# A change to a kernel

A Trainium2 kernel in raw Bass. Each change is traced through the code before it is run; then its result is given, and at the end why.

## The inputs

The reference program's inputs, by name, type and shape:

~~~text
x: float32 [2048, 256]
adj: int32 [2048, 2048]
L0_gnn_W: float32 [256, 256]
L1_gnn_W_nb: float32 [256, 256]
L1_gnn_b_nb: float32 [256]
L1_gnn_W_line: float32 [256, 256]
L1_gnn_b_line: float32 [256]
L2_gnn_W: float32 [256, 256]
L2_gnn_attn: float32 [512, 1]
L3_gnn_WQ: float32 [256, 256]
L3_gnn_WK: float32 [256, 256]
L3_gnn_WV: float32 [256, 256]
L3_gnn_we: float32 [1, 32]
L3_gnn_be: float32 [1]
~~~

## The kernel

This version passes the check below. Parts that the changes do not touch are left out, as marked.

~~~python
from contextlib import ExitStack
import numpy as np
import concourse.bass as bass
from concourse import mybir
ALU = mybir.AluOpType
ACT = mybir.ActivationFunctionType
F32 = mybir.dt.float32
F16 = mybir.dt.float16
BF16 = mybir.dt.bfloat16
F8 = mybir.dt.float8e4
U8 = mybir.dt.uint8
U16 = mybir.dt.uint16
I32 = mybir.dt.int32
U32 = mybir.dt.uint32
AX_X = mybir.AxisListType.X
ABSMAX = bass.bass_isa.ReduceOp.absmax
P = 128
N, D, H = 2048, 256, 8
DH = D // H
T = N // P
K = D // P
CH = 512
C = N // CH
TC = CH // P
NEIGHBORS = 64
EPS = 1e-5
L0_EPS = 1e-8
NEG = -(2.0 ** 120)
SCALING = float(DH) ** -0.5
H_UP = 2.0 ** 11
W_UP = 2.0 ** 13
G_DOWN = 2.0 ** -18
UNIT_UP = 2.0 ** 13
E_UP = 2.0 ** 14
UNIT_DOWN = 0.5 / UNIT_UP ** 2
ABOVE_ONE = 1.0 + 2.0 ** -23
TINY = 2.0 ** -40
LN2 = float(np.log(2.0))
W0, WNB, WLINE, W2, WQ, WK, WV, WS, WE = range(9)
A_M = 0
A_MT = A_M + T * N
A_SG, A_K4 = A_MT, A_MT + 2 * H * N
A_G = A_MT + 2 * T * N
A_R3 = A_G + T * 2 * (D + 2) * 2
A_UB = A_R3 + 2 * K * N * 2
A_XB = A_UB + 4 * N
A_F = A_XB + 4 * N
A_X = A_F + 24576
A_W = A_X + T * D * 4
A_D = A_W + 16384
A_END = A_D + 2048
def adjacency_net(nc, x, adj, weights, attn, b_nb, b_line, we, be, out, stop):
    with ExitStack() as ctx:
        def sb(name, shape, dt):
            return ctx.enter_context(nc.sbuf_tensor(name, shape, dt))
        def sem(name):
            return ctx.enter_context(nc.semaphore(name))
        arena = sb("arena", [P, A_END], U8)
        SIZE = {F32: 4, F16: 2, BF16: 2, F8: 1, U8: 1, U16: 2, I32: 4, U32: 4}
# ... lines 60 to 76 left out
        G = at(A_G, [T, 2, D + 2], F16)
# ... lines 78 to 85 left out
        hn = [at(A_F + 8192 + 4096 * b, [2, TC, D], F16) for b in range(2)]
        hT = [at(A_F + 16384 + 4096 * b, [2, K, CH], F16) for b in range(2)]
        ident = sb("ident", [P, P], BF16)
        ident16 = sb("ident16", [P, P], F16)
# ... lines 90 to 106 left out
        psum = ctx.enter_context(nc.psum_tensor("psum", [P, 8, CH], F32))
        def tp(b, dt=F16):
            return psum[:, 2 * b:2 * b + 2, :].rearrange("p a b -> p (a b)").bitcast(dt)
# ... lines 110 to 113 left out
        def stage_end(eng, k):
            eng.drain().then_inc(barrier_sem, 1)
            eng.wait_ge(barrier_sem, 5 * k)
# ... lines 117 to 129 left out
        def load_sync(sp):
            for i, w in enumerate(weights):
                sp.dma_start(wraw[:, i], w.rearrange("(k p) o -> p k o", p=P)).then_inc(w_ld, 16)
            a = attn.rearrange("(a d) o -> (o a) d", a=2)
# ... lines 134 to 163 left out
        def load_tensor(pe):
            pe.wait_ge(consts_ok, 3)
            pe.sem_inc(tp_ok, 2)
            with pe.Fori(0, T // 2) as i:
                for b in range(2):
                    pe.wait_ge(bb_ok, i * 2 + b + 3)
                    pe.wait_ge(mt_ok, i * 2 + b + 1)
                    for j in range(T):
                        last = pe.transpose(tp(b, BF16)[:, P * j:P * j + P], bb[b][:, P * j:P * j + P], ident[:])
                    last.then_inc(tp_ok, 1)
        def load_scalar(act):
            act.sem_inc(mt_ok, 2)
            with act.Fori(0, T // 2) as i:
                for b in range(2):
                    act.wait_ge(tp_ok, i * 2 + b + 3)
                    act.sem_inc(gate, 1)
                    act.activation(no_edge_T[:, :, bass.ds(i * 256 + b * P, P)],
                                   tp(b, BF16).rearrange("p (j i) -> p j i", j=T), ACT.Copy, scale=NEG
                                   ).then_inc(mt_ok, 1)
        def load_vector(dve):
            count = [0]
            def step(ins):
                count[0] += 1
                ins.then_inc(wp, 1)
                dve.wait_ge(wp, count[0])
# ... lines 189 to 243 left out
        class Front:
            def __init__(self, name):
                self.stats = sem(name + "_stats")
                self.h_ok = sem(name + "_h")
                self.split_ok = sem(name + "_split")
                self.turned = sem(name + "_turned")
                self.hT_ok = sem(name + "_hT")
                self.lin_ok = sem(name + "_linear")
                self.post_a = sem(name + "_post_act")
                self.post_v = sem(name + "_post_dve")
                self.a0, self.std_ok = sem(name + "_a"), sem(name + "_std")
# ... lines 255 to 269 left out
                def split(g):
                    dve.wait_ge(self.h_ok, TC * (g + 1))
                    if g >= 2:
                        dve.wait_ge(self.turned, g - 1)
                    dve.tensor_copy(hn[g % 2][:, 0], h32[g % 2]).then_inc(self.split_ok, 1)
                    dve.wait_ge(self.split_ok, 2 * g + 1)
                    dve.tensor_tensor(hn[g % 2][:, 1], h32[g % 2], hn[g % 2][:, 0], ALU.subtract
                                      ).then_inc(self.split_ok, 1)
# ... lines 278 to 284 left out
            def scalar(self, act):
# ... lines 286 to 288 left out
                def relu(g):
                    if g >= 2:
                        act.wait_ge(self.split_ok, 2 * (g - 1))
                    for t in range(TC):
                        i = TC * g + t
                        act.activation(h32[g % 2][:, t], xs[:, i], ACT.Relu, scale=r2[:, i:i + 1],
                                       bias=nbias[:, i:i + 1]).then_inc(self.h_ok, 1)
                def turn(g):
                    act.wait_ge(self.turned, g + 1)
                    if g >= 2:
                        act.wait_ge(self.lin_ok, g - 1)
                    act.activation(hT[g % 2].rearrange("p a b c -> p (a b c)"), tp(g % 2), ACT.Copy
                                   ).then_inc(self.hT_ok, 1)
                relu(0)
# ... lines 303 to 314 left out
                def turn(g):
                    pe.wait_ge(self.split_ok, 2 * g + 2)
                    if g >= 2:
                        pe.wait_ge(self.hT_ok, g - 1)
                    for hl in range(2):
                        for k in range(K):
                            for t in range(TC):
                                c = ((hl * K + k) * TC + t) * P
                                last = pe.transpose(tp(g % 2)[:, c:c + P], hn[g % 2][:, hl, t, P * k:P * k + P],
                                                    ident16[:])
                    last.then_inc(self.turned, 1)
                def lin(g):
                    pe.wait_ge(self.hT_ok, g + 1)
                    self.linear(pe, g).then_inc(self.lin_ok, 1)
# ... lines 329 to 336 left out
        TERMS = ((0, 0), (0, 1), (1, 0))
        def product(pe, dst, lhs, rhs):
            n = 0
            for a, b in TERMS:
                for k in range(K):
                    last = pe.matmul(dst, lhs(a, k), rhs(b, k), start=(n == 0), stop=(n == len(TERMS) * K - 1))
                    n += 1
            return last
        def lin_bank(t):
            return psum[:, 4 + t, :]
        def linear_rows(w, n, front):
            def linear(pe, g):
                if g >= 1:
                    pe.wait_ge(front().post_a, front().copies * g)
                    if front().adds_to_x:
                        pe.wait_ge(front().post_v, front().adds_to_x * g)
                for t in range(TC):
                    last = product(pe, lin_bank(t)[:, 0:n], lambda hl, k: hT[g % 2][:, hl, k, P * t:P * t + P],
                                   lambda hl, k: w[:, hl, k, 0:n])
                return last
            return linear
# ... lines 358 to 367 left out
        def l0_post_act(act, g):
            f = fronts[0]
            act.wait_ge(f.lin_ok, g + 1)
            act.activation(gf[:, TC * g:TC * g + TC], psum[:, 4:8, 0:D], ACT.Copy, scale=G_DOWN).then_inc(f.post_a, 1)
        def l0_post_dve(dve, g):
            f = fronts[0]
            dve.wait_ge(f.post_a, g + 1)
            i = TC * g
            dve.tensor_copy(G[:, i:i + TC, 0, 0:D], gf[:, i:i + TC]).then_inc(f.post_v, 1)
            dve.wait_ge(f.post_v, 2 * g + 1)
            dve.tensor_tensor(G[:, i:i + TC, 1, 0:D], gf[:, i:i + TC], G[:, i:i + TC, 0, 0:D], ALU.subtract
                              ).then_inc(f.post_v, 1)
        def l0_unit_vector(dve):
# ... lines 381 to 394 left out
            dve.wait_ge(l0n, T + 5)
            dve.tensor_scalar(bcol, acol, -0.5 * float(np.log(L0_EPS)), None, ALU.add).then_inc(l0n, 1)
            for g in range(C):
                b = g % 2
# ... lines 399 to 434 left out
        def l0_unit_scalar(act):
            act.wait_ge(l0n, T + 1)
            act.activation(std, veps, ACT.Sqrt).then_inc(l0n_a, 1)
            act.activation(bcol, veps, ACT.Ln).then_inc(l0n_a, 1)
            for g in range(C):
                act.wait_ge(l0b_t, g + 1)
                act.activation(WhnT[:, :, :, CH * g:CH * g + CH], tp(g % 2).rearrange("p (a b c) -> p a b c", a=2, b=K),
                               ACT.Copy).then_inc(l0b_a, 1)
            for g in range(C):
                act.wait_ge(l0u, g + 1)
                act.wait_ge(l0b_v, 6 * C)
                act.activation(u_b[:, CH * g:CH * g + CH], psum[:, 4 + g, :], ACT.Copy).then_inc(l0u_a, 1)
        den = [at(A_F + 2048 * b, [CH], F32) for b in range(2)]
        sim = [at(A_F + 4096 + 2048 * b, [CH], F32) for b in range(2)]
        num = [at(A_F + 8192 + 2048 * b, [CH], F32) for b in range(2)]
        num_hl = [at(A_F + 12288 + 2048 * b, [2, CH], F16) for b in range(3)]
        el_tmp = at(A_F + 18432, [D + 2], F32)
        el_tmp2 = at(A_F + 18432 + 1040, [D], F32)
        el_tmp3 = at(A_F + 18432 + 2064, [D], F32)
        class Attention:
            def __init__(self, name):
                self.scores = sem(name + "_scores")
                self.den = sem(name + "_den")
                self.rec = sem(name + "_rec")
                self.sim = sem(name + "_sim")
                self.num = sem(name + "_num")
                self.hi = sem(name + "_hi")
                self.lo = sem(name + "_lo")
                self.summed = sem(name + "_summed")
                self.taken = sem(name + "_taken")
                self.ep = sem(name + "_epilogue")
                self.ep_a = sem(name + "_elu")
        A0 = Attention("l0")
        S_BANK = (4, 5, 6)
        def av_step(pe, A, c, j):
            n = c * T + j
            pe.wait_ge(A.lo, n + 4)
            if j == 0:
                pe.wait_ge(A.taken, c + 1)
            e = num_hl[j % 3]
            for t in range(TC):
                o = psum[:, t, 0:D + 1]
                pe.matmul(o, e[:, 0, P * t:P * t + P], G[:, j, 0, 0:D + 1], start=(j == 0), stop=False)
                pe.matmul(o, e[:, 0, P * t:P * t + P], G[:, j, 1, 0:D + 1], start=False, stop=False)
                last = pe.matmul(o, e[:, 1, P * t:P * t + P], G[:, j, 0, 0:D + 1], start=False, stop=(j == T - 1))
            last.then_inc(A.summed, 1)
        def l0_tensor(pe):
            A = A0
            pe.sem_inc(A.scores, 3)
            pe.sem_inc(A.summed, 3)
            with pe.Fori(0, C) as c:
                def scores(j):
                    pe.wait_ge(A.sim, c * T + j + 1)
                    dst = psum[:, S_BANK[j % 3], :]
                    pe.matmul(dst, ident[:], no_edge_T[:, j, bass.ds(c * CH, CH)], start=True, stop=False)
                    m = 0
                    for a, b in TERMS:
                        for k in range(K):
                            m += 1
                            last = pe.matmul(dst, WhnT[:, a, k, P * j:P * j + P], WhnT[:, b, k, bass.ds(c * CH, CH)],
                                             start=False, stop=(m == 3 * K))
                    last.then_inc(A.scores, 1)
# ... lines 497 to 502 left out
        def l0_scalar(act):
            A = A0
# ... lines 505 to 507 left out
            with act.Fori(0, C) as c:
                def den_(j):
                    act.wait_ge(A.sim, c * T + j + 2)
                    act.sem_inc(gate, 1)
                    act.activation(den[j % 2], u_b[:, bass.ds(c * CH, CH)], ACT.Tanh, bias=bcol[:, j:j + 1]
                                   ).then_inc(A.den, 1)
                den_(0)
# ... lines 515 to 524 left out
        def l0_vector(dve):
            A = A0
# ... lines 527 to 531 left out
                def lo_(j):
                    n = c * T + j
                    dve.wait_ge(A.hi, n + 4)
                    dve.tensor_tensor(num_hl[j % 3][:, 1], num[j % 2], num_hl[j % 3][:, 0], ALU.subtract
                                      ).then_inc(A.lo, 1)
# ... lines 537 to 560 left out
        class Spread:
            def __init__(self, name):
                self.diag, self.out, self.kept = sem(name + "_diag"), sem(name + "_out"), sem(name + "_kept")
            def vector(self, dve, col):
                for g in range(C):
                    if g >= 1:
                        dve.wait_ge(self.out, g)
                    for t in range(TC):
                        i = TC * g + t
                        dve.tensor_scalar(diag[:, t], ident32[:], col(i), None, ALU.mult).then_inc(self.diag, 1)
            def tensor(self, pe):
                for g in range(C):
                    pe.wait_ge(self.diag, TC * (g + 1))
                    for t in range(TC):
                        last = pe.matmul(psum[:, 4 + g, P * t:P * t + P], ones32[:], diag[:, t], start=True,
                                         stop=True)
                    last.then_inc(self.out, 1)
            def scalar(self, act, dst):
                for g in range(C):
                    act.wait_ge(self.out, g + 1)
                    act.activation(dst[:, CH * g:CH * g + CH], psum[:, 4 + g, :], ACT.Copy).then_inc(self.kept, 1)
        diag = at(A_F + 16384, [TC, P], F32)
        gfb = [at(A_UB + 4096 * b, [TC, D], F32) for b in range(2)]
# ... lines 584 to 587 left out
        def l1_load(sp):
            sp.dma_start(b_rows[:, 0], b_nb.partition_broadcast(P)).then_inc(b_ld, 16)
            sp.dma_start(b_rows[:, 1], b_line.partition_broadcast(P)).then_inc(b_ld, 16)
        def split_post_act(i):
            def post(act, g):
                f = fronts[i]
                act.wait_ge(f.lin_ok, g + 1)
                if g >= 2:
                    act.wait_ge(f.post_v, f.per_v * (g - 1))
                act.activation(gfb[g % 2], psum[:, 4:8, 0:D], ACT.Copy, scale=G_DOWN).then_inc(f.post_a, 1)
                if i == 2:
                    act.activation(s12[:, TC * g:TC * g + TC, :], psum[:, 4:8, D:D + 2], ACT.Identity,
                                   scale=kL[:, WS:WS + 1]).then_inc(f.post_a, 1)
            return post
# ... lines 602 to 630 left out
        def l1_scalar(act):
            act.sem_inc(e_ok, 2)
            act.sem_inc(ktc_ok, 2)
            def edges(t, b, n):
                act.wait_ge(run_ok, n + 1)
                act.sem_inc(gate, 1)
                act.activation(edge[b], no_edge[:, bass.ds(t, 1), :].rearrange("p a j -> p (a j)"), ACT.Copy,
                               scale=-1.0, bias=1.0).then_inc(e_ok, 1)
            with act.Fori(0, T // 2) as i:
                for b in range(2):
                    edges(i * 2 + b, b, i * 2 + b)
                for b in range(2):
                    n = i * 2 + b
                    act.wait_ge(kt_ok, n + 3)
                    act.wait_ge(agg_ok, n + 1)
                    act.activation(keepT[b].rearrange("p j i -> p (j i)"), tp(b, BF16), ACT.Copy
                                   ).then_inc(ktc_ok, 1)
        def l1_vector(dve):
            dve.memset(cap, float(NEIGHBORS)).then_inc(l1_c, 1)
            for b in range(2):
                dve.memset(run[b][:, 0:1], 0.0).then_inc(l1_c, 1)
# ... lines 652 to 655 left out
                def count(b):
                    n = i * 2 + b
                    dve.wait_ge(e_ok, n + 3)
                    dve.wait_ge(keep_ok, n + 1)
                    dve.tensor_tensor_scan(run[b][:, 1:N + 1], edge[b], cap, 0.0, ALU.add, ALU.min
                                           ).then_inc(run_ok, 1)
                    dve.wait_ge(run_ok, n + 3)
# ... lines 663 to 686 left out
        def l1_pool(pool):
            pool.sem_inc(keep_ok, 2)
            with pool.Fori(0, T // 2) as i:
                for b in range(2):
                    n = i * 2 + b
                    pool.wait_ge(run_ok, n + 3)
                    pool.wait_ge(kt_ok, n + 1)
                    nc.gpsimd.tensor_tensor(keep[b], run[b][:, 1:N + 1], run[b][:, 0:N], ALU.subtract
                                            ).then_inc(keep_ok, 1)
        def l1_tensor(pe):
            pe.sem_inc(kt_ok, 2)
            pe.sem_inc(agg_ok, 2)
            with pe.Fori(0, T // 2) as i:
# ... lines 700 to 706 left out
                for b in range(2):
# ... lines 708 to 710 left out
                    for j in range(T):
                        for hl in range(2):
                            last = pe.matmul(psum[:, 4 + b, 0:D], keepT[b][:, j], G[:, j, hl, 0:D],
                                             start=(j == 0 and hl == 0), stop=(j == T - 1 and hl == 1))
                    last.then_inc(agg_ok, 1)
        s2_b = at(A_UB, [N], F32)
# ... lines 717 to 736 left out
            def step(ins):
                count[0] += 1
                ins.then_inc(l2p, 1)
                dve.wait_ge(l2p, count[0])
# ... lines 741 to 751 left out
        def l2_pre_tensor(pe):
            spread_s2.tensor(pe)
            pe.wait_ge(spread_s2.kept, C)
            for j in range(T):
                for hl in range(2):
                    last = pe.matmul(psum[:, 0, 0:D + 1], ones16[:], G[:, j, hl, 0:D + 1],
                                     start=(j == 0 and hl == 0), stop=(j == T - 1 and hl == 1))
            last.then_inc(cs_ok, 1)
            spread_a.tensor(pe)
            pe.wait_ge(spread_a.kept, C)
            spread_b.tensor(pe)
        def l2_pre_scalar(act):
            spread_s2.scalar(act, s2_b)
            for t in range(T):
                if t >= 2:
                    act.wait_ge(mx_ok, t - 1)
                act.activation(mneg[t % 2], no_edge[:, t], ACT.Copy, scale=NEG).then_inc(mneg_ok, 1)
            act.wait_ge(cs_ok, 1)
            act.activation(colsum[:, 0:D + 1], psum[:, 0, 0:D + 1], ACT.Copy).then_inc(csk_ok, 1)
            spread_a.scalar(act, a_b)
            spread_b.scalar(act, b_b)
        A2 = Attention("l2")
        def l2_tensor(pe):
            pe.sem_inc(A2.summed, 3)
            with pe.Fori(0, C) as c:
                for j in range(T):
                    av_step(pe, A2, c, j)
        def l2_scalar(act):
            A = A2
            for s in (A.den, A.num, A.hi):
                act.sem_inc(s, 3)
            with act.Fori(0, C) as c:
                def fifth(j):
                    act.wait_ge(A.rec, c * T + j + 2)
                    act.sem_inc(gate, 1)
                    act.activation(den[j % 2], b_b[:, bass.ds(c * CH, CH)], ACT.Identity, bias=s2fifth[:, j:j + 1]
                                   ).then_inc(A.den, 1)
                fifth(0)
                fifth(1)
                for j in range(T):
                    n = c * T + j
                    act.wait_ge(A.sim, n + 4)
                    act.wait_ge(A.lo, n + 2)
                    act.activation(num[j % 2], sim[j % 2], ACT.Exp).then_inc(A.num, 1)
                    act.wait_ge(A.num, n + 4)
                    act.wait_ge(A.summed, n + 1)
                    act.activation(num_hl[j % 3][:, 0], num[j % 2], ACT.Copy, scale=E_UP).then_inc(A.hi, 1)
                    if j + 2 < T:
                        fifth(j + 2)
                for t in range(TC):
                    act.wait_ge(A.ep, c * 7 * TC + t * 7 + 7)
                    act.activation(el_tmp3, el_tmp2, ACT.Exp).then_inc(A.ep_a, 1)
        def l2_vector(dve):
            A = A2
            for s in (A.rec, A.sim, A.lo):
                dve.sem_inc(s, 3)
            dve.sem_inc(A.taken, 1)
            dve.sem_inc(A.ep, 2)
            with dve.Fori(0, C) as c:
                def lo_(j):
                    n = c * T + j
                    dve.wait_ge(A.hi, n + 4)
                    dve.scalar_tensor_tensor(num_hl[j % 3][:, 1], num[j % 2], E_UP, num_hl[j % 3][:, 0], ALU.mult,
                                             ALU.subtract).then_inc(A.lo, 1)
                for j in range(T):
                    n = c * T + j
                    dve.wait_ge(A.den, n + 4)
                    dve.wait_ge(A.num, n + 2)
                    dve.scalar_tensor_tensor(sim[j % 2], a_b[:, bass.ds(c * CH, CH)], s12[:, j, 1:2], den[j % 2],
                                             ALU.add, ALU.max).then_inc(A.rec, 1)
                    dve.wait_ge(A.rec, n + 4)
                    dve.tensor_tensor(sim[j % 2], sim[j % 2],
                                      no_edge_T[:, j, bass.ds(c * CH, CH)], ALU.add
                                      ).then_inc(A.sim, 1)
                    if j >= 1:
                        lo_(j - 1)
                lo_(T - 1)
                dve.wait_ge(A.summed, c * T + T + 3)
                for t in range(TC):
                    o = psum[:, t, 0:D + 1]
                    k0 = c * 7 * TC + t * 7 + 2
                    i = c * TC + t
                    dve.wait_ge(A.ep, k0)
                    dve.scalar_tensor_tensor(el_tmp[:, 0:D + 1], colsum[:, 0:D + 1], empty[:, bass.ds(i, 1)], o,
                                             ALU.mult, ALU.add).then_inc(A.ep, 1)
                    dve.wait_ge(A.ep, k0 + 1)
                    dve.reciprocal(tiny[:, 0:1], el_tmp[:, D:D + 1]).then_inc(A.ep, 1)
                    dve.wait_ge(A.ep, k0 + 2)
                    dve.tensor_scalar(tiny[:, 1:2], tiny[:, 0:1], kG[:, W2:W2 + 1], None, ALU.mult).then_inc(A.ep, 1)
                    dve.wait_ge(A.ep, k0 + 3)
                    dve.tensor_scalar(el_tmp[:, 0:D], el_tmp[:, 0:D], tiny[:, 1:2], None, ALU.mult
                                      ).then_inc(A.ep, 1)
                    dve.wait_ge(A.ep, k0 + 4)
                    dve.tensor_scalar(el_tmp2, el_tmp[:, 0:D], 0.0, None, ALU.min).then_inc(A.ep, 1)
                    dve.wait_ge(A.ep, k0 + 5)
                    dve.scalar_tensor_tensor(el_tmp[:, 0:D], el_tmp[:, 0:D], 0.0, xs[:, bass.ds(i, 1), :].rearrange(
                        "p a d -> p (a d)"), ALU.max, ALU.add).then_inc(A.ep, 1)
                    dve.wait_ge(A.ep, k0 + 6)
                    dve.wait_ge(A.ep_a, i + 1)
                    dve.scalar_tensor_tensor(xs[:, bass.ds(i, 1), :].rearrange("p a d -> p (a d)"), el_tmp3, -1.0,
                                             el_tmp[:, 0:D], ALU.add, ALU.add).then_inc(A.ep, 1)
                dve.wait_ge(A.ep, c * 7 * TC + 7 * TC + 2)
                dve.sem_inc(A.taken, 1)
        q_c = at(A_SG, [K, 2, N], F16)
        k_c = at(A_SG + 16384, [K, 2, N], F16)
        q4 = at(A_R3, [H, N], F16)
        k4 = at(A_K4, [H, N], F16)
        q_lin = sem("f3_qk_linear")
        vf = zline
        def l3_linear(pe, g):
            f = fronts[3]
            if g >= 1:
                pe.wait_ge(f.post_a, 3 * g)
            for w, bank in ((wsq, 4), (wsk, 6)):
                for d in range(K):
                    last = product(pe, psum[:, bank + d, :], lambda hl, k: w[:, hl, k, P * d:P * d + P],
                                   lambda hl, k: hT[g % 2][:, hl, k])
            last.then_inc(q_lin, 1)
            pe.wait_ge(f.post_a, 3 * g + 1)
            for t in range(TC):
                last = product(pe, psum[:, 4 + t // 2, D * (t % 2):D * (t % 2) + D],
                               lambda hl, k: hT[g % 2][:, hl, k, P * t:P * t + P], lambda hl, k: wsv[:, hl, k])
            return last
        def l3_post_act(act, g):
            f = fronts[3]
            act.wait_ge(q_lin, g + 1)
            if g >= 1:
                act.wait_ge(f.post_v, 6 * g)
            act.activation(gfb[0].rearrange("p t d -> p (t d)"), psum[:, 4:6, :].rearrange("p a b -> p (a b)"),
                           ACT.Copy, scale=-G_DOWN).then_inc(f.post_a, 1)
            act.activation(gfb[1].rearrange("p t d -> p (t d)"), psum[:, 6:8, :].rearrange("p a b -> p (a b)"),
                           ACT.Identity, scale=sc[:, 5:6], bias=wec[:, 0:1]).then_inc(f.post_a, 1)
            act.wait_ge(f.lin_ok, g + 1)
            act.activation(vf.rearrange("p t d -> p (t d)"), psum[:, 4:6, :].rearrange("p a b -> p (a b)"),
                           ACT.Copy, scale=G_DOWN).then_inc(f.post_a, 1)
        def l3_post_dve(dve, g):
            f = fronts[3]
            r = TC * g
            for i, (src, dst) in enumerate((
                    (gfb[0].rearrange("p t d -> p (t d)").rearrange("p (a b) -> p a b", a=K),
                     lambda hl: q_c[:, :, hl, CH * g:CH * g + CH]),
                    (gfb[1].rearrange("p t d -> p (t d)").rearrange("p (a b) -> p a b", a=K),
                     lambda hl: k_c[:, :, hl, CH * g:CH * g + CH]),
                    (vf, lambda hl: G[:, r:r + TC, hl, 0:D]))):
                dve.wait_ge(f.post_a, 3 * g + i + 1)
                dve.tensor_copy(dst(0), src).then_inc(f.post_v, 1)
                dve.wait_ge(f.post_v, 6 * g + 2 * i + 1)
                dve.tensor_tensor(dst(1), src, dst(0), ALU.subtract).then_inc(f.post_v, 1)
        x_save = nc.dram_tensor("x_save", (N, D), F32, kind="Internal").ap().rearrange("(t p) d -> p t d", p=P)
        lay_ld, lay_late, xs_ld = sem("l3_rows_laid"), sem("l3_rows_laid_late"), sem("l3_x_saved")
        qk_dram = nc.dram_tensor("qk_rows", (2, K, 2, P, N), F16, kind="Internal").ap()
        qk_saved = sem("l3_qk_saved")
        def rows_of_heads(eng, dst, which, k, r, hl, cols, done):
            eng.dma_start(dst[DH * r:DH * r + DH, 4 * k:4 * k + 4, cols],
                          qk_dram[which, k, hl, :, cols].rearrange("(h p) c -> p h c", p=DH)).then_inc(done, 16)
        def l3_lay_sync(sp):
            for g in range(C):
                cols = slice(CH * g, CH * g + CH)
                for i, c in ((1, k_c), (0, q_c)):
                    sp.wait_ge(fronts[3].post_v, 6 * g + (2, 4)[i])
                    for k in range(K):
                        sp.dma_start(qk_dram[i, k, :, :, cols].rearrange("l p c -> p l c"), c[:, k, :, cols]
                                     ).then_inc(qk_saved, 16)
                sp.wait_ge(qk_saved, 16 * 4 * (g + 1))
                for r in range(4):
                    rows_of_heads(sp, q4, 0, 0, r, r // 2, cols, lay_ld)
                    for k in range(K):
                        rows_of_heads(sp, k4, 1, k, r, r % 2, cols, lay_ld)
                if g == 0:
                    sp.dma_start(x_save, xs).then_inc(xs_ld, 16)
            sp.wait_ge(xs_ld, 16)
            sp.wait_ge(lay_ld, 16 * 12 * C)
        HB = 2 * CH
        SLOTS = [(0, 0)] + [s for h in range(1, H) for s in ((h, 0), (h - 1, 1))] + [(H - 1, 1)]
        FIRST, SECOND = ({h: SLOTS.index((h, q)) for h in range(H)} for q in range(2))
        m3 = [at(A_F + 8192 * b, [N], F32) for b in range(2)]
        hb = [at(A_F + 16384 + 4096 * b, [T, P], U16) for b in range(2)]
        bits = at(A_W, [N], U16)
        x_in = [at(A_W + 4096 + 1024 * b, [D], F32) for b in range(2)]
        res = [at(A_W + 6144 + 1024 * b, [D], F32) for b in range(2)]
        o_hi = at(A_W + 8192, [D], F32)
        ms = [at(o, [N], F32) for o in (A_X, A_X + 8192, A_W + 9216)]
        picks = [at(A_SG + 16384 * b, [H, N], F8) for b in range(2)]
        names = ("scores", "row_min", "picks", "packed", "bits", "unpacked", "values", "out_hi", "out",
                 "mask")
        sc_ok, tt_ok, sg_ok, pk_ok, pe_ok, up_ok, av_ok, oa_ok, od_ok, m3_ok = (
            sem("l3_" + n) for n in names)
        xt_ld, st_ok = [sem("l3_x0"), sem("l3_x1")], [sem("l3_stored0"), sem("l3_stored1")]
        gate_v, gate_t = sem("dve_gate"), sem("pe_gate")
        row_min = sb("row_min", [P, 2, H], F32)
        PS_OFF, MS_OFF = (0, 1), (0, 2)
        def ms_of(par, h):
            return (h + MS_OFF[par]) % 3
        def need(eng, s, v):
            if not isinstance(v, int) or v > 0:
                eng.wait_ge(s, v)
        def steps(eng, step):
            step(0, 0, 0)
            step(1, 0, 1)
            with eng.Fori(1, T // 2 - 1) as i:
                step(i * 2, i, 0)
                step(i * 2 + 1, i, 1)
            step(T - 2, T // 2 - 1, 0)
            step(T - 1, T // 2 - 1, 1)
            step(T, T // 2, 0)
            step(T + 1, T // 2, 1)
        def has(n, delay):
            return not isinstance(n, int) or 0 <= n - delay < T
        def l3_tensor(pe):
            def step(n, k, par):
                def scores(s):
                    h, q = SLOTS[s]
                    buf = (s + PS_OFF[par]) % 3
                    if isinstance(n, int) and n == 0 and q == 0 and h == H // 2:
                        pe.wait_ge(lay_late, 16 * 4)
                    if s >= 3:
                        need(pe, tt_ok, n * 16 + s - 2)
                    else:
                        old = max(o for o in range(13, 16) if (o + PS_OFF[1 - par]) % 3 == buf)
                        need(pe, tt_ok, n * 16 + old - 15)
                    for c in range(2):
                        last = pe.matmul(psum[:, 2 * buf + c, :], q4[:, h, bass.ds(n * P, P)],
                                         k4[:, h, HB * q + CH * c:HB * q + CH * c + CH], start=True, stop=True)
                    last.then_inc(sc_ok, 1)
                def pack(g):
                    need(pe, sg_ok, n * 8)
                    need(pe, pe_ok, n * 4 - 4 + g)
                    pe.sem_inc(gate_t, 1)
                    for kb in range(4):
                        for h in range(H):
                            j = 4 * g + kb
                            last = pe.matmul(psum[:, 6, P * kb:P * kb + P], picks[1 - par][:, h, P * j:P * j + P],
                                             head_bit[:, h], start=(h == 0), stop=(h == H - 1))
                    last.then_inc(pk_ok, 1)
                def values(d, h):
                    need(pe, up_ok, n * 8 - 8 * d + h + 1)
                    if h == 0:
                        need(pe, od_ok, n * 2 - 2 * d + 4)
                    for j in range(T):
                        last = pe.matmul(psum[:, 7, 64 * h:64 * h + 64], hb[h % 2][:, j].bitcast(F16),
                                         G[:, j, :, DH * h:DH * h + DH], start=(j == 0), stop=(j == T - 1))
                    last.then_inc(av_ok, 1)
                late = {s: h for s, h in zip(PE_VALUES_LATE, range(4, H))}
                early = {s: h for s, h in zip(PE_VALUES, range(4))}
                packs = {s: g for g, s in enumerate(PE_PACK)}
                for s in range(16):
                    if has(n, 0):
                        scores(s)
                    if s in late and has(n, 2):
                        values(2, late[s])
                    if s in packs and has(n, 1):
                        pack(packs[s])
                    if s in early and has(n, 1):
                        values(1, early[s])
            pe.wait_ge(lay_ld, 16 * 12 * C)
            steps(pe, step)
        PE_VALUES_LATE, PE_PACK, PE_VALUES = (0, 1, 2, 3), (4, 6, 8, 9), (12, 13, 14, 15)
        DVE_UNPACK, DVE_TAKE, ACT_MASK = (10, 11, 12, 13, 14, 15), 5, 6
        def l3_vector(dve):
            def step(n, k, par):
                def scan(s):
                    h, q = SLOTS[s]
                    buf = (s + PS_OFF[par]) % 3
                    need(dve, sc_ok, n * 16 + s + 1)
                    if q == 0:
                        if h >= 3:
                            need(dve, sg_ok, n * 8 + h - 2)
                        else:
                            old = max(o for o in range(5, 8) if ms_of(1 - par, o) == ms_of(par, h))
                            need(dve, sg_ok, n * 8 + old - 7)
                    else:
                        need(dve, tt_ok, n * 16 + FIRST[h] + 1)
                    if s == 0:
                        need(dve, m3_ok, n + 1)
                    dve.sem_inc(gate_v, 1)
                    part = slice(HB * q, HB * q + HB)
                    dve.tensor_tensor_reduce(ms[ms_of(par, h)][:, part],
                                             psum[:, 2 * buf:2 * buf + 2, :].rearrange("p a b -> p (a b)"),
                                             m3[par][:, part], 1.0, -0.5 * NEG if q == 0 else row_min[:, 0, h:h + 1],
                                             ALU.add, ALU.min, row_min[:, q, h:h + 1]).then_inc(tt_ok, 1)
                def unpack(d, h):
                    need(dve, pe_ok, n * 4 + 4 - 4 * d)
                    need(dve, av_ok, n * 8 - 8 * d + h - 1)
                    dve.tensor_scalar(hb[h % 2].rearrange("p j i -> p (j i)"), bits, 14 - h, 0x4000,
                                      ALU.logical_shift_left, ALU.bitwise_and).then_inc(up_ok, 1)
                def take():
                    need(dve, oa_ok, n - 1)
                    lo = psum[:, 7, :].rearrange("p (h a d) -> p h a d", h=H, a=2)[:, :, 1, :]
                    dve.scalar_tensor_tensor(o_hi.rearrange("p (h d) -> p h d", h=H), lo, sc[:, 6:7],
                                             o_hi.rearrange("p (h d) -> p h d", h=H), ALU.mult, ALU.add
                                             ).then_inc(od_ok, 1)
                def add_x():
                    need(dve, od_ok, n * 2 - 4 + 5)
                    need(dve, xt_ld[par], k * 16)
                    need(dve, st_ok[par], k * 16)
                    dve.tensor_tensor(res[par], o_hi, x_in[par], ALU.add).then_inc(od_ok, 1)
                if has(n, 2):
                    unpack(2, 6)
                    unpack(2, 7)
                for s in range(16):
                    if has(n, 0):
                        scan(s)
                    if s == DVE_TAKE and has(n, 2):
                        take()
                    if s == DVE_TAKE + 1 and has(n, 2):
                        add_x()
                    if s in DVE_UNPACK and has(n, 1):
                        unpack(1, DVE_UNPACK.index(s))
            dve.tensor_scalar(sc[:, 6:7], kG[:, WV:WV + 1], 1.0 / 16, None, ALU.mult).then_inc(l3c, 1)
            dve.tensor_scalar(sc[:, 7:8], bec[:], -1.0, None, ALU.mult).then_inc(l3c, 1)
            dve.wait_ge(l3c, 2)
            dve.sem_inc(od_ok, 4)
            steps(dve, step)
        l3c = sem("l3_const")
        def l3_scalar(act):
            def step(n, k, par):
                def sign(h):
                    need(act, tt_ok, n * 16 + SECOND[h] + 1)
                    if h == 0:
                        need(act, pk_ok, n * 4 - 4)
                    act.sem_inc(gate, 1)
                    act.activation(picks[par][:, h], ms[ms_of(par, h)], ACT.Sign, bias=row_min[:, 1, h:h + 1],
                                   scale=-1.0, saturate=False).then_inc(sg_ok, 1)
                def to_bits(g):
                    need(act, pk_ok, n * 4 - 4 + g + 1)
                    need(act, up_ok, n * 8 - 8)
                    act.activation(bits[:, CH * g:CH * g + CH], psum[:, 6, :], ACT.Copy, bias=float(2 ** H - 1)
                                   ).then_inc(pe_ok, 1)
                def mask(m):
                    if m > 1 or not isinstance(m, int):
                        act.wait_ge(tt_ok, m * 16 - 16)
                    act.sem_inc(gate, 1)
                    act.activation(m3[m % 2 if isinstance(m, int) else 1 - par],
                                   no_edge[:, bass.ds(m, 1), :].rearrange("p a j -> p (a j)"), ACT.Identity,
                                   scale=-NEG, bias=sc[:, 7:8]).then_inc(m3_ok, 1)
                if isinstance(n, int) and n == 0:
                    mask(0)
                for h in range(H):
                    if has(n, 0):
                        sign(h)
                    if h == ACT_MASK and has(n, -1):
                        mask(n + 1)
                    if h == 1 and has(n, 2):
                        need(act, av_ok, n * 8 - 8)
                        need(act, od_ok, n * 2 - 4 + 4)
                        hi = psum[:, 7, :].rearrange("p (h a d) -> p h a d", h=H, a=2)[:, :, 0, :]
                        act.activation(o_hi.rearrange("p (h d) -> p h d", h=H), hi, ACT.Identity, scale=sc[:, 6:7]
                                       ).then_inc(oa_ok, 1)
                    if 1 <= h <= 4 and has(n, 1):
                        to_bits(h - 1)
            act.wait_ge(l3c, 2)
            steps(act, step)
        def l3_sync(sp):
            for r in range(4):
                rows_of_heads(sp, q4, 0, 1, r, r // 2, slice(0, N), lay_late)
            sp.wait_ge(lay_late, 16 * 4)
            for s in st_ok:
                sp.sem_inc(s, 16)
            with sp.Fori(0, T // 2) as i:
                for par in range(2):
                    n = i * 2 + par
                    sp.wait_ge(od_ok, n * 2 + 2)
                    sp.dma_start(x_in[par], x_save[:, bass.ds(n, 1), :]).then_inc(xt_ld[par], 16)
                    sp.wait_ge(od_ok, n * 2 + 6)
                    sp.dma_start(out_t[:, bass.ds(n, 1), :], res[par]).then_inc(st_ok[par], 16)
            for s in st_ok:
                sp.wait_ge(s, 16 + 16 * (T // 2))
        fronts = {}
        def new_front(i, name, copies, adds_to_x, w, n, pa, pv, linear=None):
            f = Front(name)
            f.copies, f.adds_to_x = copies, adds_to_x
            f.post_act, f.post_dve = pa, pv
            f.linear = linear or linear_rows(w, n, lambda: fronts[i])
            fronts[i] = f
        new_front(0, "f0", 1, 0, ws0, D, l0_post_act, l0_post_dve)
        new_front(1, "f1", 1, 8, ws1, 2 * D, split_post_act(1), split_post_dve(1))
        new_front(2, "f2", 2, 0, ws2, D + 2, split_post_act(2), split_post_dve(2))
        new_front(3, "f3", 3, 0, None, 0, l3_post_act, l3_post_dve, l3_linear)
        fronts[1].per_v, fronts[2].per_v = 8, 2
        block = ctx.enter_context(nc.Block())
        def finish_sync(sp):
            sp.dma_start(out_t, xs).then_inc(x_ld, 16)
            sp.wait_ge(x_ld, 32)
        def restore_vector(dve):
            dve.wait_ge(dg, 2 * T + 1)
            with dve.Fori(0, T) as i:
                dve.tensor_scalar(no_edge_T_flat[:, bass.ds(i * (N + P), P)], diag_save[:, bass.ds(i, 1), :], NEG, None,
                                  ALU.mult).then_inc(dg, 1)
        def front_stage(i):
            return dict(vector=fronts[i].vector, scalar=fronts[i].scalar, tensor=fronts[i].tensor)
        stages = [
            dict(sync=load_sync, pool=load_pool, vector=load_vector, scalar=load_scalar, tensor=load_tensor),
            front_stage(0),
            dict(vector=l0_unit_vector, scalar=l0_unit_scalar, tensor=l0_unit_tensor),
            dict(vector=l0_vector, scalar=l0_scalar, tensor=l0_tensor),
            dict(sync=l1_load, vector=lambda e: (restore_vector(e), fronts[1].vector(e)), scalar=fronts[1].scalar,
                 tensor=fronts[1].tensor),
            dict(pool=l1_pool, vector=l1_vector, scalar=l1_scalar, tensor=l1_tensor),
            front_stage(2),
            dict(vector=l2_pre_vector, scalar=l2_pre_scalar, tensor=l2_pre_tensor),
            dict(vector=l2_vector, scalar=l2_scalar, tensor=l2_tensor),
            dict(sync=l3_lay_sync, **front_stage(3)),
            dict(sync=l3_sync, vector=l3_vector, scalar=l3_scalar, tensor=l3_tensor),
        ]
        if stop:
            stages = stages[:stop]
        def run_stages(eng, name):
            for k, s in enumerate(stages):
                if name in s:
                    s[name](eng)
                stage_end(eng, k + 1)
        @block.sync
        def _(sp):
            run_stages(sp, "sync")
            if stop:
                finish_sync(sp)
        @block.gpsimd
        def _(pool):
            run_stages(pool, "pool")
        @block.vector
        def _(dve):
            run_stages(dve, "vector")
        @block.scalar
        def _(act):
            run_stages(act, "scalar")
        @block.tensor
        def _(pe):
            run_stages(pe, "tensor")
def kernel(**inputs):
    import numpy as np
    import concourse.bacc as bacc
    from concourse.bass_utils import run_bass_kernel_spmd
    nc = bacc.Bacc("TRN2", target_bir_lowering=False, num_devices=1)
    arrays = {}
    def given(name, array):
        arrays[name] = np.ascontiguousarray(array)
        return nc.dram_tensor(name, array.shape, mybir.dt.from_np(array.dtype), kind="ExternalInput").ap()
    g = {k: np.asarray(v) for k, v in inputs.items()}
    x, adj = given("x", g["x"]), given("adj", g["adj"])
    weights = [given("w0_T", g["L0_gnn_W"].T), given("w_nb_T", g["L1_gnn_W_nb"].T),
               given("w_line_T", g["L1_gnn_W_line"].T), given("w2", g["L2_gnn_W"]),
               given("wq_T", g["L3_gnn_WQ"].T), given("wk_T", g["L3_gnn_WK"].T), given("wv_T", g["L3_gnn_WV"].T)]
    attn, b_nb, b_line = given("attn", g["L2_gnn_attn"]), given("b_nb", g["L1_gnn_b_nb"]), given("b_line", g["L1_gnn_b_line"])
    we, be = given("we", g["L3_gnn_we"]), given("be", g["L3_gnn_be"])
    out = nc.dram_tensor("out", (N, D), F32, kind="ExternalOutput").ap()
    adjacency_net(nc, x, adj, weights, attn, b_nb, b_line, we, be, out, 0)
    r = run_bass_kernel_spmd(nc, [arrays], core_ids=[0])
    return r.results[0]["out"]
~~~

## The check

Each version is built for the chip and then run in the instruction-level simulator with its race detector on. The run must end, and the outputs must be finite and agree with the reference within bounds. A version can fail by a data race, a semaphore race, a deadlock, NaN or inf, wrong values, a read of memory that it has not written, or a refusal by the build. The simulator fills memory that was never written with NaN and refuses most reads of bytes that still belong to an earlier tile.

## Change 1, to the kernel above

~~~diff
--- before.py
+++ after.py
@@ -977,10 +977,11 @@
                     need(pe, sg_ok, n * 8)
                     need(pe, pe_ok, n * 4 - 4 + g)
                     pe.sem_inc(gate_t, 1)
-                    for kb in range(4):
+                    for kb in range(TC):
                         for h in range(H):
-                            j = 4 * g + kb
-                            last = pe.matmul(psum[:, 6, P * kb:P * kb + P], picks[1 - par][:, h, P * j:P * j + P],
+                            j = TC * g + kb
+                            c = P * kb
+                            last = pe.matmul(psum[:, 6, c:c + P], picks[1 - par][:, h, P * j:P * j + P],
                                              head_bit[:, h], start=(h == 0), stop=(h == H - 1))
                     last.then_inc(pk_ok, 1)
                 def values(d, h):
@@ -991,22 +992,22 @@
                         last = pe.matmul(psum[:, 7, 64 * h:64 * h + 64], hb[h % 2][:, j].bitcast(F16),
                                          G[:, j, :, DH * h:DH * h + DH], start=(j == 0), stop=(j == T - 1))
                     last.then_inc(av_ok, 1)
-                late = {s: h for s, h in zip(PE_VALUES_LATE, range(4, H))}
-                early = {s: h for s, h in zip(PE_VALUES, range(4))}
-                packs = {s: g for g, s in enumerate(PE_PACK)}
                 for s in range(16):
                     if has(n, 0):
                         scores(s)
-                    if s in late and has(n, 2):
-                        values(2, late[s])
-                    if s in packs and has(n, 1):
-                        pack(packs[s])
-                    if s in early and has(n, 1):
-                        values(1, early[s])
+                    for h in range(H):
+                        if PE_VALUES[h] == 16 + s and has(n, 2):
+                            values(2, h)
+                    for g in range(C):
+                        if PE_PACK[g] == s and has(n, 1):
+                            pack(g)
+                    for h in range(H):
+                        if PE_VALUES[h] == s and has(n, 1):
+                            values(1, h)
             pe.wait_ge(lay_ld, 16 * 12 * C)
             steps(pe, step)
-        PE_VALUES_LATE, PE_PACK, PE_VALUES = (0, 1, 2, 3), (4, 6, 8, 9), (12, 13, 14, 15)
-        DVE_UNPACK, DVE_TAKE, ACT_MASK = (10, 11, 12, 13, 14, 15), 5, 6
+        PE_PACK, PE_VALUES = (4, 7, 9, 11), (14, 15, 16, 17, 18, 18, 19, 20)
+        DVE_UNPACK, DVE_TAKE, ACT_MASK = (11, 12, 13, 14, 15, 15, 16, 17), 6, 5
         def l3_vector(dve):
             def step(n, k, par):
                 def scan(s):
@@ -1045,9 +1046,6 @@
                     need(dve, xt_ld[par], k * 16)
                     need(dve, st_ok[par], k * 16)
                     dve.tensor_tensor(res[par], o_hi, x_in[par], ALU.add).then_inc(od_ok, 1)
-                if has(n, 2):
-                    unpack(2, 6)
-                    unpack(2, 7)
                 for s in range(16):
                     if has(n, 0):
                         scan(s)
@@ -1055,8 +1053,11 @@
                         take()
                     if s == DVE_TAKE + 1 and has(n, 2):
                         add_x()
-                    if s in DVE_UNPACK and has(n, 1):
-                        unpack(1, DVE_UNPACK.index(s))
+                    for h in range(H):
+                        if DVE_UNPACK[h] == 16 + s and has(n, 2):
+                            unpack(2, h)
+                        if DVE_UNPACK[h] == s and has(n, 1):
+                            unpack(1, h)
             dve.tensor_scalar(sc[:, 6:7], kG[:, WV:WV + 1], 1.0 / 16, None, ALU.mult).then_inc(l3c, 1)
             dve.tensor_scalar(sc[:, 7:8], bec[:], -1.0, None, ALU.mult).then_inc(l3c, 1)
             dve.wait_ge(l3c, 2)
@@ -1097,8 +1098,8 @@
                         hi = psum[:, 7, :].rearrange("p (h a d) -> p h a d", h=H, a=2)[:, :, 0, :]
                         act.activation(o_hi.rearrange("p (h d) -> p h d", h=H), hi, ACT.Identity, scale=sc[:, 6:7]
                                        ).then_inc(oa_ok, 1)
-                    if 1 <= h <= 4 and has(n, 1):
-                        to_bits(h - 1)
+                    if h < 4 and has(n, 1):
+                        to_bits(h)
             act.wait_ge(l3c, 2)
             steps(act, step)
         def l3_sync(sp):
~~~

### Trace

1. Hunks, in order.
- `pack`: `range(4)` becomes `range(TC)`, `j = TC * g + kb`, `c = P * kb`; PSUM bank 6, `picks`, `pk_ok`.
- PE slot loop: lookup by scan of `PE_VALUES` and `PE_PACK`; bank 7, `hb`, `up_ok`, `od_ok`, `av_ok`.
- Constants: packs at 4, 7, 9, 11; values at 14, 15, 16, 17, 18, 18, 19, 20; unpacks at 11, 12, 13, 14, 15, 15, 16, 17; `DVE_TAKE` 6; `ACT_MASK` 5.
- DVE: leading `unpack(2, 6)`, `unpack(2, 7)` removed; unpacks placed by table; `bits`, `hb`, `pe_ok`, `av_ok`, `up_ok`.
- ACT: `to_bits(h)` after sign h for h = 0..3; bank 6, `bits`, `pk_ok`, `up_ok`, `pe_ok`.

2. `pack`: TC = 512/128 = 4, so indices are unchanged.

3. New orders in step n. S = scores, V = scan, U = unpack, W = values.
- PE: S0, W(2,2); S1, W(2,3); S2, W(2,4), W(2,5); S3, W(2,6); S4, W(2,7), pack0; S5; S6; S7, pack1; S8; S9, pack2; S10; S11, pack3; S12; S13; S14, W(1,0); S15, W(1,1).
- DVE: V0, U(2,6); V1, U(2,7); V2..V5; V6, take; V7, add_x; V8..V10; V11, U(1,0); V12, U(1,1); V13, U(1,2); V14, U(1,3); V15, U(1,4), U(1,5).
- ACT: sign0, bits0; sign1, o_hi, bits1; sign2, bits2; sign3, bits3; sign4; sign5, mask(n+1); sign6; sign7.
Each tile still receives heads 0..7 of values and unpack in ascending order, so `av_ok` and `up_ok` counts per tile (8 each) keep their meaning. C = 4 packs per step.

4. Slots. SLOTS: 0:(0,0), 1:(1,0), 2:(0,1), 3:(2,0), 4:(1,1), 5:(3,0), 6:(2,1), 7:(4,0), 8:(3,1), 9:(5,0), 10:(4,1), 11:(6,0), 12:(5,1), 13:(7,0), 14:(6,1), 15:(7,1). SECOND[h] = 2h+2 for h<7, SECOND[7] = 15. Scan (h,0), h≥3, waits `sg_ok >= n*8 + h - 2`, that is sign(h−3). So V5 needs sign0, V7 sign1, V9 sign2, V11 sign3, V13 sign4. S(s) needs `tt_ok >= n*16 + s - 2`, that is V(s−3).

5. Question: does the end of the step close a cycle between unpack and values? U(1,h) waits `av_ok >= n*8 - 8 + h - 1`: the values of head h−2 of tile n−1. U(1,2) needs W(1,0), issued after S14; S14 needs V11, already run. W(1,0) needs U(1,0), after V11, and `od_ok >= n*2 + 2`. `od_ok` starts at 4, tile m adds take 4+2m+1 and add_x 4+2m+2; for m = n−2 add_x gives 2n+2, issued after V7 of step n. Reachable. U(1,3), after V14, needs W(1,1), after S15, which needs V12. Reachable.

6. U(1,4), after V15, needs `av_ok >= 8n - 5`: head 2 of tile n−1, that is W(2,2) of step n+1, after S0 of step n+1. That S0 waits `tt_ok >= (n+1)*16 + old - 15`, old in 13..15, a scan of step n; all scans of step n precede U(1,4) on DVE. W(2,2) needs U(1,2). Met. U(1,5) needs W(2,3) of step n+1, after S1 of step n+1, which again waits only on a step-n scan; W(2,3) needs U(1,3). Met. S2 likewise, then W(2,4), W(2,5) need U(1,4), U(1,5). S3 of n+1 needs V0 of n+1, which follows U(1,5). W(2,6) needs U(2,6), after V0, which needs `av_ok` for head 4: W(2,4), issued before S3. S4 needs V1; W(2,7) needs U(2,7), which needs W(2,5). V0 needs `sg_ok` of a step-n sign and `m3_ok`. No cycle among these.

7. Question: does moving `to_bits` one sign earlier block ACT against DVE? Step 1, first step with packs (`has(1,1)`). bits g waits `pk_ok >= g + 1`, pack g. pack g waits `pe_ok >= g`, bits g−1.
- sign0 needs V2. bits0 needs pack0, after S4 (needs V1). Met.
- sign1 needs V4. bits1 needs pack1, after S7; S7 needs V4. Met; S5, S6 need V2, V3.
- V5 needs sign0, V7 needs sign1: both issued before bits1.
- sign2 needs V6. bits2 needs pack2, after S9, which needs V6; S8 needs V5. Met.
- sign3 needs V8; V8 needs S8. bits3 needs pack3, after S11, which needs V8; S10 needs V7. Met. V9 needs sign2, V11 sign3. Each sign precedes the blocking bits. No cycle in step 1.

8. Middle step n ≥ 2 adds o_hi, take, add_x. bits0 also waits `up_ok >= n*8 - 8`: U(2,7), after V1. U(2,7) waits `pe_ok >= 4n - 4`, earlier step. o_hi after sign1 waits `av_ok >= 8n - 8`: W(2,7), after S4; and `od_ok >= 2n`: add_x of tile n−3, previous step. take, after V6, waits `oa_ok >= n - 1`: o_hi, which needs sign1 (V4) and before it bits0 (pack0, after W(2,7)). Met. V7 follows take. add_x waits `xt_ld[par]`, `st_ok[par]` at k*16; SP loads tile m after `od_ok >= 2m + 2`, add_x of tile m−2, but first stores tile m−1 after `od_ok >= 2m + 4`, add_x of m−1. Unchanged and reachable. U(1,0) after V11 needs `pe_ok >= 4n`: bits3, after sign3 (V8) and pack3 (S11, V8). Met.

9. mask(n+1) after sign5 waits `tt_ok >= 16n`: all scans of step n−1, the last readers of `m3[1 - par]`. The wait is unchanged. V0 of n+1 needs `m3_ok >= n + 2`, given by it.

10. Tail. Step 16: no scores or scans; PE runs W(2,2..7), packs, W(1,0), W(1,1). W(2,2), W(2,3) of tile 14 satisfy U(1,4), U(1,5) of step 15. ACT: bits0, o_hi, bits1..3. DVE: U(2,6), U(2,7), take, add_x, U(1,0..5); U(1,4), U(1,5) need step 17's W(2,2), W(2,3), unblocked. Step 17 completes tile 15. At the `Fori` edges each engine loops on its own; waits use n directly, but for add_x's on `xt_ld[par]` and `st_ok[par]`, at k*16.

11. Races. `hb[h % 2]` rewrite by U of head h waits for values of head h−2, its previous reader; for h = 0, 1 the count 8n−9, 8n−8 names heads 6, 7 of the previous tile. `bits` rewrite waits all eight unpacks. Bank 7: W(1,0) with `start` waits add_x of tile n−2, which follows take through `od_ok >= 2n + 1`, and take follows the ACT read through `oa_ok`; take reads after W(2,7) via `oa_ok`. W(1,1) has no `od_ok` wait but follows W(1,0) on PE. Bank 6: pack g waits bits g−1; pack0 waits `pe_ok >= 4n - 4`. `picks[par]`: sign0 waits `pk_ok >= 4n - 4`; later signs follow on ACT. Each head's group in bank 7 runs start to stop before the next starts; the Trainium skill, PSUM — Partial Sum Buffer, states that `first_mm` clears bits, not data, so finished heads survive across steps.

12. Two unpacks now sit adjacent on DVE, U(1,4) and U(1,5): different `hb` buffers, both only read `bits`. U after scan touches no shared bytes. Removed block: its waits moved with the calls. Semaphore increments stay on one engine each in the same per-tile order, so each wait value names the same increment.

13. Weighing. No cycle, no lost wait, counts preserved. The riskiest point is U(1,4)/U(1,5) depending on the next step's W(2,2)/W(2,3); it closes because S0..S2 wait only `need(pe, tt_ok, n * 16 + old - 15)`, scans that precede those unpacks. The version should pass.

Verdict before the run: it passes the check (chance of passing: 90 in 100).

### Result

The version passed the check.

## Why change 1 passed

A near version failed with a data race:

~~~text
PsumBankConflict: PSUM bank conflict (core 0): Activation READ(psum) and the earlier PE WRITE(psum) both use PSUM bank 6, partitions 0-31, and nothing orders them: the earlier instruction is PE instruction #3978 and engine Activation is only synchronized with PE instructions through #3962.
Prior Instruction I-5986 :  PE Matmult out=[dt.float32@psum_set+3456:[[4096, 128], [1, 128]]] in=[dt.bfloat16@head_bit_set+896:[[1024, 128], [1, 128]], dt.float8e4@arena_set+47488:[[206976, 128], [1, 128]]] start_tensor_calc=False stop_tensor_calc=True tile_size=(128, 128) tile_position=(0, 0)  update:S[l3_packed]++1
[cut]
~~~

From that version to this one (the hunks that bear on the fault; 3 others are left out):

~~~diff
--- before.py
+++ after.py
@@ -976,10 +976,10 @@
                 def pack(g):
                     need(pe, sg_ok, n * 8)
-                    need(pe, pe_ok, n * 8 - 8 + g - 1)
+                    need(pe, pe_ok, n * 4 - 4 + g)
                     pe.sem_inc(gate_t, 1)
-                    for kb in range(2):
+                    for kb in range(TC):
                         for h in range(H):
-                            j = 2 * g + kb
-                            c = P * (j % 4)
+                            j = TC * g + kb
+                            c = P * kb
                             last = pe.matmul(psum[:, 6, c:c + P], picks[1 - par][:, h, P * j:P * j + P],
                                              head_bit[:, h], start=(h == 0), stop=(h == H - 1))
@@ -1007,5 +1007,5 @@
             pe.wait_ge(lay_ld, 16 * 12 * C)
             steps(pe, step)
-        PE_PACK, PE_VALUES = (4, 4, 6, 7, 8, 9, 10, 11), (14, 15, 16, 17, 18, 18, 19, 20)
+        PE_PACK, PE_VALUES = (4, 7, 9, 11), (14, 15, 16, 17, 18, 18, 19, 20)
         DVE_UNPACK, DVE_TAKE, ACT_MASK = (11, 12, 13, 14, 15, 15, 16, 17), 6, 5
         def l3_vector(dve):
@@ -1070,13 +1070,12 @@
                     need(act, tt_ok, n * 16 + SECOND[h] + 1)
                     if h == 0:
-                        need(act, pk_ok, n * 8 - 8)
+                        need(act, pk_ok, n * 4 - 4)
                     act.sem_inc(gate, 1)
                     act.activation(picks[par][:, h], ms[ms_of(par, h)], ACT.Sign, bias=row_min[:, 1, h:h + 1],
                                    scale=-1.0, saturate=False).then_inc(sg_ok, 1)
                 def to_bits(g):
-                    need(act, pk_ok, n * 8 - 8 + g + 1)
+                    need(act, pk_ok, n * 4 - 4 + g + 1)
                     need(act, up_ok, n * 8 - 8)
-                    c = 2 * P * (g % 2)
-                    act.activation(bits[:, 2 * P * g:2 * P * g + 2 * P], psum[:, 6, c:c + 2 * P], ACT.Copy, bias=float(2 ** H - 1)
+                    act.activation(bits[:, CH * g:CH * g + CH], psum[:, 6, :], ACT.Copy, bias=float(2 ** H - 1)
                                    ).then_inc(pe_ok, 1)
                 def mask(m):
~~~

The exposed place is PSUM bank 6, which `pack` writes on PE and `to_bits` reads on ACT, both at new slots. `need(pe, pe_ok, n * 4 - 4 + g)` holds pack g until `to_bits(g - 1)` has read the whole bank. `need(act, pk_ok, n * 4 - 4 + g + 1)` holds the read until pack g ends, so the two engines strictly alternate.

The near version split the bank into column halves and waited `n * 8 - 8 + g - 1`, letting PE run one pack ahead. I-5986 writes at `psum_set+3456`, which is 6 × 512 + 384, so `j % 4` is 3. `head_bit_set+896` is head 7, so this is the last matmul of an odd pack. #3978 lies 16 after #3962, one pack of 2 × 8 matmuls. With `PE_PACK` starting 4, 4, the pair is likely `pack(1)` against `to_bits(0)`, on disjoint columns.

The deciding rule is in the Trainium skill, "PSUM — Partial Sum Buffer": two engines on one bank and quadrant collide even at different addresses. The message agrees. The reordered slots also close no wait cycle, since S0 to S2 wait only on scans issued before the late unpacks. Neither version has a chip result: not run.

The trace in hindsight. Step 11 decided the race question: "pack g waits bits g−1; pack0 waits `pe_ok >= 4n - 4`" is the wait the near version loosened. Steps 5 to 10 decided the deadlock question; their counts (`8n - 5` for head 2, `2n + 2` for add_x of tile n−2, `16n` for the mask) recount correctly, and the finished run confirms them in the simulator. Step 13 ranked the unpack and values cycle riskiest, while the near version broke at bank 6, which step 11 closed without stating the per-bank rule. No step rested on left-out lines or a guess.

To carry over. When matmul groups that each have their own ScalarE evacuation are moved or split within one PSUM bank and quadrant, check that the PE wait covers the read of the immediately preceding group. Disjoint columns of the same bank and quadrant do not permit PE to run one group ahead.
